# A change to a kernel

A Trainium2 kernel in raw Bass. Each change is traced through the code before it is run; then its result is given, and at the end why.

## The inputs

From the reference program:

~~~python
kernel_name = 'mk_adj_resnorm_d2_adj_r2_864c64'
~~~

The reference program's inputs, by name, type and shape:

~~~text
x: float32 [16, 512, 128]
adj: float32 [16, 512, 512]
L1_gnn_w_se: float32 [3, 128]
L1_gnn_b_se: float32 [3]
L1_gnn_conv1_w: float32 [128, 128, 1]
L1_gnn_bn1_g: float32 [128]
L1_gnn_bn1_b: float32 [128]
L1_gnn_bn1_m: float32 [128]
L1_gnn_bn1_v: float32 [128]
L1_gnn_conv2_w: float32 [128, 128, 17]
L1_gnn_bn2_g: float32 [128]
L1_gnn_bn2_b: float32 [128]
L1_gnn_bn2_m: float32 [128]
L1_gnn_bn2_v: float32 [128]
L1_gnn_w_msg: float32 [128, 128]
L1_gnn_b_msg: float32 [128]
L1_gnn_w_ih: float32 [384, 256]
L1_gnn_b_ih: float32 [384]
L1_gnn_w_hh: float32 [384, 128]
L1_gnn_b_hh: float32 [384]
~~~

## The kernel

This version passes the check below. Parts that the changes do not touch are left out, as marked.

~~~python
from contextlib import ExitStack
import numpy as np
import concourse.bass as bass
from concourse import mybir
F32 = mybir.dt.float32
F32R = mybir.dt.float32r
ALU = mybir.AluOpType
ACT = mybir.ActivationFunctionType
AX = mybir.AxisListType
B, N, D = 16, 512, 128
T = N // 128
SE = 3
TAPS = 17
PAD = TAPS // 2
HT = (TAPS + 1) // 2
HALF = N // 2
HW = HALF + PAD
EPS = 1e-5
MIN_NORM = 1e-15
MAX_NORM = 1.0 - 0.004
ARTANH_MAX = float(np.float32(1 - 1e-07))
SERIES_BELOW = 0.25
SERIES = [1.0 / (2 * k + 1) for k in range(8)]
(V_G1, V_B1, V_M1, V_V1, V_G2, V_B2, V_M2, V_V2, V_IR, V_IZ, V_IN, V_HR, V_HZ, V_HN, V_SE) = range(15)
N_VEC = 15
(C_MU, C_NU, C_AA, C_BA, C_CA, C_AB, C_BB, C_CB) = range(8)
(W_SC1, W_BI1, W_SC2, W_BI2, W_HR, W_HZ, W_N, W_HHN, W_NU, W_T1, W_T2, W_T3, W_T4) = range(13)
# ... lines 28 to 42 left out
def build(nc, x, adj_t, w_conv2, w_gru, w_small, vectors, b_msg, rows_const, ident_in, out):
    with ExitStack() as ctx:
        def sem(name):
            return ctx.enter_context(nc.semaphore(name))
        def sb(name, shape, dt=F32, where=ctx):
            return where.enter_context(nc.sbuf_tensor(name, shape, dt))
        def psum(name):
            return ctx.enter_context(nc.psum_tensor(name, [128, 512], F32))
        bank_a = [psum("bank_a0"), psum("bank_a1")]
        bank_c = psum("bank_c")
        bank_p = psum("bank_p")
        bank_x = psum("bank_x")
        bank_y = psum("bank_y")
# ... lines 56 to 58 left out
        adj_hi = sb("adj_hi", [128, T, N], F32R)
        adj_lo = sb("adj_lo", [128, T, N], F32R)
        conv_hi = sb("conv_hi", [128, 3, HT, 128], F32R)
        conv_lo = sb("conv_lo", [128, 3, HT, 128], F32R)
        gru_hi = sb("gru_hi", [128, 9, 128], F32R)
        gru_lo = sb("gru_lo", [128, 9, 128], F32R)
        small_hi = sb("small_hi", [128, 3, 128], F32R)
        small_lo = sb("small_lo", [128, 3, 128], F32R)
        ident = sb("ident", [128, 128])
        vec = sb("vec", [128, N_VEC])
# ... lines 69 to 75 stand in the diff
        xt = sb("xt", [128, T, 128])
        xt_hi = sb("xt_hi", [128, T, 128], F32R)
        xt_lo = sb("xt_lo", [128, T, 128], F32R)
        supp = sb("supp", [128, N])
        supp_sq = sb("supp_sq", [128, T, 128])
        ss = sb("ss", [128, T])
        norm0 = sb("norm0", [128, T])
# ... lines 83 to 86 left out
        y1 = sb("y1", [128, T, 128])
        st1 = sb("st1", [128, T, 6])
        mv1 = sb("mv1", [128, 3, T])
        ve1 = sb("ve1", [128, T])
# ... lines 91 to 94 left out
        x1t_lo = [sb(f"x1t_lo{i}", [128, N], F32R) for i in range(2)]
        h = sb("h", [128, 3, HW])
# ... lines 97 to 111 stand in the diff
        am_lo = sb("am_lo", [128, T, N], F32R)
        msg = sb("msg", [128, T, 128])
# ... lines 114 to 124 left out
        xc_hi = sb("xc_hi", [128, N], F32R)
        xc_lo = sb("xc_lo", [128, N], F32R)
# ... lines 127 to 135 left out
        y2 = sb("y2", [128, T, 128])
        st2 = sb("st2", [128, T, 6])
        mv2 = sb("mv2", [128, 3, T])
# ... lines 139 to 157 stand in the diff
        xr_dram = x.rearrange("b (t p) d -> b p t d", p=128)
        adj_dram = adj_t.rearrange("b (t p) i -> b p t i", p=128)
        out_dram = out.rearrange("b (t p) d -> b p t d", p=128)
        def row_of(dram, b):
            return dram[b] if isinstance(b, int) else dram[bass.ds(b, 1)].rearrange("a p t d -> (a p) t d")
        def cast_r(ap):
            return ap
# ... lines 165 to 199 stand in the diff
                store(n - 3, 0)
                load(n + 1, 0)
                store(n - 2, 1)
            load(B - 1, 1)
            for b in range(B - 4, B):
                store(b, b % 2)
            for par in range(2):
# ... lines 207 to 223 stand in the diff
                pool.tensor_tensor(xt[:], x_rows[par][:], a_all, ALU.mult).then_inc(S["xt_done"], 1)
                pool.tensor_tensor(xt_hi[:], x_rows[par][:], a_all, ALU.mult).then_inc(S["xt_hi_done"], 1)
                pool.wait_ge(S["xt_done"], n + 1)
                pool.wait_ge(S["xt_hi_done"], n + 1)
                pool.tensor_tensor(xt_lo[:], xt[:], xt_hi[:].bitcast(F32), ALU.subtract).then_inc(S["xt_lo_done"], 1)
            def adj_low(n, par):
                for t in range(T):
                    pool.wait_ge(S["adj_hi_done"], at(n, T, t + 1))
                    pool.tensor_tensor(adj_lo[:, t, :], adj_sb[par][:, t, :], adj_hi[:, t, :].bitcast(F32),
# ... lines 233 to 239 stand in the diff
                pool.wait_ge(S["nn_done"], t + 1)
                pool.tensor_tensor(xd[:], x1t[par][:], nn[:], ALU.subtract).then_inc(S["xd_done"], 1)
# ... lines 242 to 277 stand in the diff
                    act.wait_ge(S["supp_mm"], n)
                for t in range(T):
# ... lines 280 to 286 stand in the diff
                    act.activation(supp_sq[:, t, :], bank_x[:, t * 128:(t + 1) * 128], ACT.Square,
                                   accum_out=ss[:, t:t + 1]).then_inc(S["ss_done"], 1)
            def front_tanh(n):
                act.wait_ge(S["norm_done"], n + 1)
                act.activation(th[:], norm[:], ACT.Tanh).then_inc(S["th_done"], 1)
            def front_x1t(n, par):
                act.wait_ge(S["x1t_mm"], n + 1)
                act.activation(x1t_hi[par][:], bank_x[:], ACT.Copy)
                act.activation(x1t[par][:], bank_x[:], ACT.Copy).then_inc(S["x1t_out"], 1)
                act.activation(x1_bias[:], bank_x[:], ACT.Identity, bias=der[:, W_BI2:W_BI2 + 1]
                               ).then_inc(S["x1t_out"], 1)
# ... lines 298 to 329 left out
            def main_exp(b, t):
                act.wait_ge(S["dist_mm"], at(b, T, t + 1))
                act.activation(e[:, t, :], bank_a[t % 2][:], ACT.Exp, scale=2.0).then_inc(S["exp_done"], 1)
            def main_amhi(b, t):
                act.wait_ge(S["am_done"], at(b, T, t + 1))
                act.activation(am_hi[:, t, :], e[:, t, :], ACT.Copy).then_inc(S["amhi_done"], 1)
            def main_conv_hi(b):
                act.wait_ge(S["cv_done"], b + 1)
                act.activation(xc_hi[:], cv[:], ACT.Relu).then_inc(S["xc_hi_done"], 1)
# ... lines 339 to 386 stand in the diff
            def small(ins):
                steps[0] += 1
                ins.then_inc(S["small_step"], 1)
                dve.wait_ge(S["small_step"], steps[0])
            for buf in (h, h_hi, h_lo):
# ... lines 392 to 460 stand in the diff
                dve.wait_ge(S["norm_done"], n + 1)
                dve.reciprocal(rnorm[:], norm[:]).then_inc(S["rnorm_done"], 1)
                dve.wait_ge(S["rnorm_done"], n + 1)
                dve.wait_ge(S["th_done"], n + 1)
                dve.scalar_tensor_tensor(fac[:], th[:], MAX_NORM, rnorm[:], ALU.min, ALU.mult).then_inc(S["fac_done"], 1)
            def front_y1(n, par):
                dve.wait_ge(S["fac_done"], n + 1)
                for t in range(T):
                    dve.scalar_tensor_tensor(y1[:, t, :], bank_x[:, t * 128:(t + 1) * 128], fac[:, t:t + 1],
                                             x_rows[par][:, t, :], ALU.mult, ALU.add).then_inc(S["y1_done"], 1)
            def stats(y, st, mv, ve, b, y_sem, y_per, st_sem, mv_sem, ve_sem):
# ... lines 472 to 484 left out
            def front_x1(n, par):
                if not (isinstance(n, int) and n < 2):
                    dve.wait_ge(S["y2_done"], n - 1)
                dve.wait_ge(S["pow_v1"], n + 1)
                for t in range(T):
                    dve.tensor_scalar(x1_rows[par][:, t, :], y1[:, t, :], mv1[:, 0, t:t + 1], rstd1[:, t:t + 1],
                                      ALU.subtract, ALU.mult).then_inc(S["x1_done"], 1)
# ... lines 492 to 501 left out
                dve.tensor_tensor(un[:], bank_p[:], un[:], ALU.add).then_inc(S["npre_done"], 1)
            def tail_o(t):
                dve.wait_ge(S["xd_done"], t + 1)
                dve.wait_ge(S["tz_done"], t + 1)
                dve.scalar_tensor_tensor(xd[:], tz[:], 1.0, xd[:], ALU.add, ALU.mult).then_inc(S["gate_done"], 1)
                dve.wait_ge(S["gate_done"], t + 1)
                dve.scalar_tensor_tensor(o[:], xd[:], 0.5, nn[:], ALU.mult, ALU.add).then_inc(S["o_done"], 1)
            def tail_y2(t, par):
                dve.wait_ge(S["out_mm"], t + 1)
                dve.tensor_tensor(y2[:], bank_w[:].rearrange("p (t d) -> p t d", t=T), x1_rows[par][:], ALU.add
# ... lines 512 to 524 stand in the diff
                dve.wait_ge(S["hhi_done"], b + 1)
                dve.tensor_tensor(h_lo[:, 0:2, :], h[:, 0:2, :], h_hi[:, 0:2, :].bitcast(F32), ALU.subtract
                                  ).then_inc(S["hlo_done"], 1)
                dve.tensor_tensor(h[:, 2, :], h[:, 0, :], h[:, 1, :], ALU.add).then_inc(S["hsum_done"], 1)
# ... lines 529 to 531 left out
                dve.tensor_tensor(h_lo[:, 2, :], h[:, 2, :], h_hi[:, 2, :].bitcast(F32), ALU.subtract
                                  ).then_inc(S["slo_done"], 1)
            def main_q(b):
                dve.wait_ge(S["smix_done"], b + 1)
                dve.scalar_tensor_tensor(q[:], bank_y[:], vec[:, V_SE:V_SE + 1], s_mix[:], ALU.add, ALU.mult
                                         ).then_inc(S["q_done"], 1)
                dve.wait_ge(S["q_done"], b + 1)
                dve.tensor_copy(q_hi[:], q[:]).then_inc(S["qhi_done"], 1)
            def main_dab(b):
                dve.wait_ge(S["qhi_done"], b + 1)
                dve.wait_ge(S["tatb_done"], at(b, 2, 2))
                dve.scalar_tensor_tensor(da[:], q_hi[:].bitcast(F32), rows[:, C_CA:C_CA + 1], ta[:], ALU.mult, ALU.add
                                         ).then_inc(S["da_done"], 1)
# ... lines 545 to 550 stand in the diff
            def main_msglo(b):
                dve.wait_ge(S["msg_hi_done"], b + 1)
                dve.scalar_tensor_tensor(msg_lo[:], msg[:], 0.0, msg_hi[:].bitcast(F32), ALU.max, ALU.subtract
                                         ).then_inc(S["msglo_done"], 1)
            def main_am(b, par, t):
                dve.wait_ge(S["exp_done"], at(b, T, t + 1))
                dve.tensor_tensor(e[:, t, :], e[:, t, :], adj_sb[par][:, t, :], ALU.mult).then_inc(S["am_done"], 1)
            def main_amlo(b, t):
                dve.wait_ge(S["amhi_done"], at(b, T, t + 1))
                dve.tensor_tensor(am_lo[:, t, :], e[:, t, :], am_hi[:, t, :].bitcast(F32), ALU.subtract
                                  ).then_inc(S["amlo_done"], 1)
            def main_conv(b):
# ... lines 563 to 566 left out
                for g in range(2):
                    ins = dve.scalar_tensor_tensor(zv[:, g, :], bank_p[:, 0:HALF], der[:, W_SC2:W_SC2 + 1],
# ... lines 569 to 571 left out
                dve.scalar_tensor_tensor(cv[:].rearrange("p (m g) -> p g m", g=2),
                                         bank_c[:].rearrange("p (g m) -> p g m", g=2), der[:, W_SC2:W_SC2 + 1],
                                         zv, ALU.mult, ALU.add).then_inc(S["cv_done"], 1)
            def main_conv_lo(b):
                dve.wait_ge(S["xc_hi_done"], b + 1)
                dve.scalar_tensor_tensor(xc_lo[:], cv[:], 0.0, xc_hi[:].bitcast(F32), ALU.max, ALU.subtract
                                         ).then_inc(S["xc_lo_done"], 1)
# ... lines 579 to 585 stand in the diff
                main_h(b)
                main_q(b)
                main_msgv(b)
                main_dab(b)
# ... lines 590 to 637 stand in the diff
                pe.matmul(out_ap, w_hi, v_hi, start=start, stop=False)
                pe.matmul(out_ap, w_lo, v_hi, start=False, stop=False)
                return pe.matmul(out_ap, w_hi, v_lo, start=False, stop=stop)
            def front_support(n):
# ... lines 642 to 648 stand in the diff
                pe.wait_ge(S["supp_out"], n + 1)
                for t in range(T):
                    last = pe.transpose(bank_x[:, t * 128:(t + 1) * 128], supp[:, t * 128:(t + 1) * 128], ident[:])
                last.then_inc(S["srow_mm"], 1)
            def front_x1t(n, par):
                for t in range(T):
                    pe.wait_ge(S["x1_done"], at(n, T, t + 1))
                    last = pe.transpose(bank_x[:, t * 128:(t + 1) * 128], x1_rows[par][:, t, :], ident[:])
                last.then_inc(S["x1t_mm"], 1)
            def tail_rows(t):
                pe.wait_ge(S["o_done"], t + 1)
                for k in range(T):
                    last = pe.transpose(bank_w[:, k * 128:(k + 1) * 128], o[:, k * 128:(k + 1) * 128], ident[:])
                last.then_inc(S["out_mm"], 1)
            def conv_part(b, p, which):
# ... lines 664 to 667 left out
                for s in range(HT):
                    last = pe.matmul(out_ap, w[:, p, s, :], v[:, sig, s:s + HALF],
                                     start=which == 0 and s == 0, stop=which == 2 and s == HT - 1)
                return last
            def dist(b, t):
                pe.matmul(bank_a[t % 2][:], da[:, t * 128:(t + 1) * 128], db[:], start=True, stop=True
# ... lines 674 to 680 stand in the diff
                pe.wait_ge(S["x1t_lo_done"], b + 1)
                passes(bank_x[:], small_hi[:, 0, :], small_lo[:, 0, :], xh[:], xl[:]).then_inc(S["conv1_done"], 1)
# ... lines 683 to 689 stand in the diff
                    pe.wait_ge(S["msgv_done"], b)
                for k in range(T):
# ... lines 692 to 722 stand in the diff
                conv_part(b, 0, 1)
                conv_part(b, 0, 2).then_inc(S["conv2_done"], 1)
# ... lines 725 to 761 stand in the diff
    import concourse.bacc as _bacc
# ... lines 763 to 793 left out
~~~

## The check

Each version is built for the chip and then run in the instruction-level simulator with its race detector on. The run must end, and the outputs must be finite and agree with the reference within bounds. A version can fail by a data race, a semaphore race, a deadlock, NaN or inf, wrong values, a read of memory that it has not written, or a refusal by the build. The simulator fills memory that was never written with NaN and refuses most reads of bytes that still belong to an earlier tile.

## Change 1, to the kernel above

~~~diff
--- before.py
+++ after.py
@@ -69,7 +69,6 @@
         rows = sb("rows", [128, 8])
         der = sb("der", [128, 13])
         bmsg = sb("bmsg", [128, T, 128])
-        half_pow = sb("half_pow", [128, T])
         neg_half_pow = sb("neg_half_pow", [128, T])
         art = sb("art", [128, (B + 1) * T])
         x_rows = [sb(f"x_rows{i}", [128, T, 128]) for i in range(2)]
@@ -97,15 +96,18 @@
         h_hi = sb("h_hi", [128, 3, HW], F32R)
         h_lo = sb("h_lo", [128, 3, HW], F32R)
         x1_bias = sb("x1_bias", [128, N])
+        sm = [sb(f"sm{i}", [128, B * T]) for i in range(8)]
+        pow_half = sb("pow_half", [128, B * T])
+        nbias2 = sb("nbias2", [128, T])
         prep = ExitStack()
-        CH = 4
-        NB = B * T // CH
-        x_all = [sb(f"x_all{c}", [128, NB, 128], where=prep) for c in range(CH)]
+        EARLY = 2
+        CHUNKS = [(2, 6), (6, 11), (11, B)]
+        x_all = [sb(f"x_all{c}", [128, (b1 - b0) * T, 128], where=prep) for c, (b0, b1) in enumerate(CHUNKS)]
+        x_sq = [sb(f"x_sq{i}", [128, T, 128], where=prep) for i in range(EARLY)]
         w2_st = sb("w2_st", [128, TAPS, 128], where=prep)
         filt = sb("filt", [128, 2, HT, 128], where=prep)
         gru_st = sb("gru_st", [128, 9, 128], where=prep)
         small_st = sb("small_st", [128, 3, 128], where=prep)
-        sm = [sb(f"sm{i}", [128, B * T], where=prep) for i in range(8)]
         prep.close()
         e = sb("e", [128, T, N])
         am_hi = sb("am_hi", [128, T, N], F32R)
@@ -139,19 +141,19 @@
         ve2 = sb("ve2", [128, T])
         rstd2 = sb("rstd2", [128, T])
         y_out = [sb(f"y_out{i}", [128, T, 128]) for i in range(2)]
-        names = """prep_x0 prep_x1 prep_x2 prep_x3 prep_w2 prep_gru prep_small prep_vec adj_in0 adj_in1
+        names = """prep_x0 prep_x1 prep_x2 prep_rows prep_ident prep_bmsg prep_w2 prep_gru prep_small prep_vec adj_in0 adj_in1
             x_in0 x_in1 stored0 stored1
-            sq_done ssum_done small_step root_done ln_done ln_ready art_done pool_const pad_done
-            vec_step vec_eps vec_pow vec_done filt_done wsplit_hi wsplit_lo
+            sq_early sq_done ssum_early ssum_done ss_ready small_step root_done ln_done ln_ready art_done pool_const pad_done
+            vec_step vec_eps vec_pow vec_done filt_done filt_split conv_hi_done gru_hi_done small_lo_done conv_lo_done gru_lo_done
             xt_done xt_hi_done xt_lo_done adj_hi_done adj_lo_done pow_ns pow_v1 pow_v2 xd_done
             conv1_done se_done msg_mm ghn_mm conv_p1 conv2_done dist_mm supp_mm srow_mm out_mm nmp_mm
             r_mm z_mm n_mm x1t_mm
-            tr_done tz_done h_done smix_done nn_done msg_hi_done ghn_done tatb_done exp_done
+            tr_done tz_done h_done smix_done small_hi_done nn_done msg_hi_done ghn_done tatb_done exp_done
             supp_out ss_done th_done xc_hi_done nm_hi_done x1t_out
             un_done npre_done hhi_done hlo_done hsum_done shi_done slo_done q_done qhi_done da_done dadb_done
             msgv_done msglo_done gate_done o_done am_done amhi_done amlo_done norm_done rnorm_done fac_done
             y1_done st1_done mv1_done ve1_done x1_done cz_done cv_done xc_lo_done
-            y2_done st2_done mv2_done ve2_done out_done nm_lo_done x1t_lo_done""".split()
+            y2_done st2_done mv2_done ve2_done nb2_done out_done nm_lo_done x1t_lo_done""".split()
         S = {n: sem(n) for n in names}
         def at(b, per, k):
             return b * per + k
@@ -165,35 +167,34 @@
         block = ctx.enter_context(nc.Block())
         @block.sync
         def _(sp):
-            def load_x(b, par, turn):
+            def load_x(b, par):
                 sp.dma_start(x_rows[par][:], row_of(xr_dram, b)).then_inc(S[f"x_in{par}"], 16)
-            def load_adj(b, par, turn):
+            def load_adj(b, par):
                 sp.dma_start(adj_sb[par][:], row_of(adj_dram, b)).then_inc(S[f"adj_in{par}"], 16)
             def load(n, par):
                 sp.wait_ge(S["y1_done"], at(n - 2, T, T))
-                load_x(n, par, None)
+                load_x(n, par)
                 sp.wait_ge(S["am_done"], at(n - 2, T, T))
                 sp.wait_ge(S["adj_lo_done"], at(n - 2, T, T))
-                load_adj(n, par, None)
+                load_adj(n, par)
             def store(b, par):
                 sp.wait_ge(S["out_done"], at(b, T, T))
                 sp.dma_start(row_of(out_dram, b), y_out[par][:]).then_inc(S[f"stored{par}"], 16)
-            x_chunks = x.rearrange("(c b) (t p) d -> c p (b t) d", c=CH, p=128)
             sp.dma_start(vec[:], vectors).then_inc(S["prep_vec"], 16)
-            sp.dma_start(rows[:], rows_const).then_inc(S["prep_vec"], 16)
-            for c in range(CH):
-                sp.dma_start(x_all[c][:], x_chunks[c]).then_inc(S[f"prep_x{c}"], 16)
-                if c == 0:
-                    sp.dma_start(small_st[:], w_small).then_inc(S["prep_small"], 16)
-                    sp.dma_start(w2_st[:], w_conv2).then_inc(S["prep_w2"], 16)
-            sp.dma_start(ident[:], ident_in).then_inc(S["prep_vec"], 16)
+            sp.dma_start(rows[:], rows_const).then_inc(S["prep_rows"], 16)
+            load_x(0, 0)
+            load_x(1, 1)
+            load_adj(0, 0)
+            sp.dma_start(small_st[:], w_small).then_inc(S["prep_small"], 16)
+            sp.dma_start(w2_st[:], w_conv2).then_inc(S["prep_w2"], 16)
+            sp.dma_start(ident[:], ident_in).then_inc(S["prep_ident"], 16)
+            sp.dma_start(gru_st[:], w_gru).then_inc(S["prep_gru"], 16)
             sp.dma_start(bmsg[:], b_msg.rearrange("(a c d) -> a c d", a=1, c=1).to_broadcast([128, T, 128])
-                         ).then_inc(S["prep_vec"], 16)
-            load_x(0, 0, None)
-            load_adj(0, 0, None)
-            sp.dma_start(gru_st[:], w_gru).then_inc(S["prep_gru"], 16)
-            load_x(1, 1, None)
-            load_adj(1, 1, None)
+                         ).then_inc(S["prep_bmsg"], 16)
+            for c, (b0, b1) in enumerate(CHUNKS):
+                sp.dma_start(x_all[c][:], x[b0:b1].rearrange("b (t p) d -> p (b t) d", p=128)
+                             ).then_inc(S[f"prep_x{c}"], 16)
+            load_adj(1, 1)
             load(2, 0)
             with sp.Fori(3, B - 1, 2) as n:
                 load(n, 1)
@@ -207,17 +208,21 @@
                 sp.wait_ge(S[f"stored{par}"], 16 * (B // 2))
         @block.gpsimd
         def _(pool):
-            pool.memset(half_pow[:], 0.5).then_inc(S["pool_const"], 1)
+            pool.memset(pow_half[:], 0.5).then_inc(S["pool_const"], 1)
             pool.memset(neg_half_pow[:], -0.5).then_inc(S["pool_const"], 1)
             pool.wait_ge(S["pool_const"], 2)
             pool.wait_ge(S["vec_eps"], 2)
             pool.tensor_tensor(der[:, W_T3:W_T3 + 2], der[:, W_T1:W_T1 + 2], neg_half_pow[:, 0:2], ALU.pow
                                ).then_inc(S["vec_pow"], 1)
+            def roots(part, b0, b1):
+                pool.wait_ge(S["ss_ready"], part)
+                c = slice(b0 * T, b1 * T)
+                pool.tensor_tensor(sm[1][:, c], sm[0][:, c], pow_half[:, c], ALU.pow).then_inc(S["root_done"], 1)
             def xt_split(n, par, turn):
                 pool.wait_ge(S[f"x_in{par}"], turn)
-                if isinstance(n, int) and n == 0:
-                    pool.wait_ge(S["art_done"], 1)
-                else:
+                if isinstance(n, int):
+                    pool.wait_ge(S["art_done"], 1 if n < EARLY else 2)
+                if not (isinstance(n, int) and n == 0):
                     pool.wait_ge(S["supp_mm"], n)
                 a = art[:, n * T:(n + 1) * T] if isinstance(n, int) else art[:, bass.ds(n * T, T)]
                 a_all = a.unsqueeze(2).to_broadcast([128, T, 128])
@@ -233,7 +238,7 @@
                                        ALU.subtract).then_inc(S["adj_lo_done"], 1)
             def front_pows(n):
                 pool.wait_ge(S["ss_done"], at(n, T, T))
-                pool.tensor_tensor(norm0[:], ss[:], half_pow[:], ALU.pow).then_inc(S["pow_ns"], 1)
+                pool.tensor_tensor(norm0[:], ss[:], pow_half[:, 0:T], ALU.pow).then_inc(S["pow_ns"], 1)
                 pool.wait_ge(S["ve1_done"], n + 1)
                 pool.tensor_tensor(rstd1[:], ve1[:], neg_half_pow[:], ALU.pow).then_inc(S["pow_v1"], 1)
             def tail_xd(t, par):
@@ -242,36 +247,44 @@
             def tail_pow(t):
                 pool.wait_ge(S["ve2_done"], t + 1)
                 pool.tensor_tensor(rstd2[:], ve2[:], neg_half_pow[:], ALU.pow).then_inc(S["pow_v2"], 1)
-            def step(b, par, first=False, last=False, in_turn=None):
+            def step(b, par, first=False, front=True, ahead=None):
                 n, t = b + 1, b - 1
-                if not last:
-                    xt_split(n, 1 - par, in_turn)
                 if not first:
                     tail_xd(t, 1 - par)
-                if not last:
-                    adj_low(n, 1 - par)
+                if front:
                     front_pows(n)
+                if ahead is not None:
+                    xt_split(b + 2, par, ahead)
                 if not first:
                     tail_pow(t)
+                if ahead is not None:
+                    adj_low(b + 2, par)
+            roots(1, 0, EARLY)
+            adj_low(0, 0)
             xt_split(0, 0, 16)
-            adj_low(0, 0)
             front_pows(0)
-            step(0, 0, first=True, in_turn=16)
-            with pool.Fori(1, B - 1, 2) as b:
-                step(b, 1, in_turn=8 * b + 24)
-                step(b + 1, 0, in_turn=8 * b + 24)
-            step(B - 1, 1, last=True)
+            xt_split(1, 1, 16)
+            adj_low(1, 1)
+            roots(2, EARLY, B)
+            step(0, 0, first=True, ahead=32)
+            with pool.Fori(1, B - 3, 2) as b:
+                step(b, 1, ahead=8 * b + 24)
+                step(b + 1, 0, ahead=8 * b + 40)
+            step(B - 3, 1, ahead=16 * (B // 2))
+            step(B - 2, 0)
+            step(B - 1, 1, front=False)
             tail_xd(B - 1, 1)
             tail_pow(B - 1)
         @block.scalar
         def _(act):
-            for c in range(CH):
-                act.wait_ge(S[f"prep_x{c}"], 16)
-                act.activation(x_all[c][:], x_all[c][:], ACT.Square).then_inc(S["sq_done"], 1)
-            act.wait_ge(S["ssum_done"], CH + 1)
-            act.activation(sm[1][:], sm[0][:], ACT.Sqrt).then_inc(S["root_done"], 1)
-            act.wait_ge(S["ln_ready"], 1)
-            act.activation(sm[5][:], sm[4][:], ACT.Ln).then_inc(S["ln_done"], 1)
+            act.wait_ge(S["x_in0"], 16)
+            act.activation(x_sq[0][:], x_rows[0][:], ACT.Square).then_inc(S["sq_early"], 1)
+            act.wait_ge(S["x_in1"], 16)
+            act.activation(x_sq[1][:], x_rows[1][:], ACT.Square).then_inc(S["sq_early"], 1)
+            def logs(part, b0, b1):
+                act.wait_ge(S["ln_ready"], part)
+                c = slice(b0 * T, b1 * T)
+                act.activation(sm[5][:, c], sm[4][:, c], ACT.Ln).then_inc(S["ln_done"], 1)
             def adj_high(n, par, turn):
                 act.wait_ge(S[f"adj_in{par}"], turn)
                 if not (isinstance(n, int) and n == 0):
@@ -280,7 +293,7 @@
                     act.activation(adj_hi[:, t, :], adj_sb[par][:, t, :], ACT.Copy).then_inc(S["adj_hi_done"], 1)
             def front_support(n):
                 act.wait_ge(S["supp_mm"], n + 1)
-                act.activation(supp[:], bank_y[:], ACT.Copy).then_inc(S["supp_out"], 1)
+                act.activation(supp[:], bank_p[:], ACT.Copy).then_inc(S["supp_out"], 1)
             def front_squares(n):
                 act.wait_ge(S["srow_mm"], n + 1)
                 for t in range(T):
@@ -339,48 +352,79 @@
             def main_nm_hi(b):
                 act.wait_ge(S["nmp_mm"], b + 1)
                 act.activation(nm_hi[:], bank_y[:], ACT.Copy).then_inc(S["nm_hi_done"], 1)
-            def step(b, par, first=False, last=False, in_turn=None):
+            def tail_out(t, par, stored):
+                act.wait_ge(S["nb2_done"], t + 1)
+                if stored is not None:
+                    act.wait_ge(S[f"stored{par}"], stored)
+                for k in range(T):
+                    act.activation(y_out[par][:, k, :], y2[:, k, :], ACT.Identity, bias=nbias2[:, k:k + 1],
+                                   scale=rstd2[:, k:k + 1]).then_inc(S["out_done"], 1)
+            def step(b, par, first=False, front=True, ahead=None, stored=None):
                 n, t = b + 1, b - 1
                 if not first:
                     tail_rz(t)
                 main_h(b)
                 main_mix(b)
-                if not last:
-                    adj_high(n, 1 - par, in_turn)
                 if not first:
                     tail_n(t)
                 main_tab(b)
                 main_msg(b)
                 main_ghn(b)
+                if front:
+                    front_support(n)
                 main_exp(b, 0)
                 main_exp(b, 1)
-                if not last:
-                    front_support(n)
+                if front:
+                    front_squares(n)
+                main_amhi(b, 0)
+                main_amhi(b, 1)
                 main_exp(b, 2)
                 main_exp(b, 3)
-                if not last:
-                    front_squares(n)
-                for k in range(T):
-                    main_amhi(b, k)
-                if not last:
+                if front:
                     front_tanh(n)
+                main_amhi(b, 2)
+                main_amhi(b, 3)
+                if first:
+                    logs(2, EARLY, B)
                 main_conv_hi(b)
                 main_nm_hi(b)
-                if not last:
+                if front:
                     front_x1t(n, 1 - par)
+                if ahead is not None:
+                    adj_high(b + 2, par, ahead)
+                if not first:
+                    tail_out(t, 1 - par, stored)
+            logs(1, 0, EARLY)
             adj_high(0, 0, 16)
+            act.wait_ge(S["prep_small"], 16)
+            act.activation(small_hi[:], small_st[:], ACT.Copy).then_inc(S["small_hi_done"], 1)
+            act.wait_ge(S["filt_split"], 1)
+            act.activation(conv_hi[:, 1:3, :, :], filt[:], ACT.Copy).then_inc(S["conv_hi_done"], 1)
+            act.activation(conv_hi[:, 0, :, :], w2_st[:, 0:TAPS:2, :], ACT.Copy).then_inc(S["conv_hi_done"], 1)
+            act.wait_ge(S["prep_gru"], 16)
+            act.activation(gru_hi[:], gru_st[:], ACT.Copy).then_inc(S["gru_hi_done"], 1)
+            for c in range(len(CHUNKS)):
+                act.wait_ge(S[f"prep_x{c}"], 16)
+                act.activation(x_all[c][:], x_all[c][:], ACT.Square).then_inc(S["sq_done"], 1)
+                if c == 0:
+                    front_support(0)
+                    front_squares(0)
+                    front_tanh(0)
             act.wait_ge(S["vec_done"], 1)
-            front_support(0)
-            front_squares(0)
-            front_tanh(0)
             front_x1t(0, 0)
-            step(0, 0, first=True, in_turn=16)
-            with act.Fori(1, B - 1, 2) as b:
-                step(b, 1, in_turn=8 * b + 24)
-                step(b + 1, 0, in_turn=8 * b + 24)
-            step(B - 1, 1, last=True)
+            adj_high(1, 1, 16)
+            step(0, 0, first=True, ahead=32)
+            step(1, 1, ahead=32)
+            step(2, 0, ahead=48)
+            with act.Fori(3, B - 3, 2) as b:
+                step(b, 1, ahead=8 * b + 24, stored=8 * b - 8)
+                step(b + 1, 0, ahead=8 * b + 40, stored=8 * b - 8)
+            step(B - 3, 1, ahead=16 * (B // 2), stored=8 * (B - 3) - 8)
+            step(B - 2, 0, stored=8 * (B - 3) - 8)
+            step(B - 1, 1, front=False, stored=8 * (B - 1) - 8)
             tail_rz(B - 1)
             tail_n(B - 1)
+            tail_out(B - 1, 1, 8 * (B - 1) - 8)
         @block.vector
         def _(dve):
             steps = [0]
@@ -392,69 +436,70 @@
                 v = buf[:] if buf is h else buf[:].bitcast(F32)
                 dve.memset(v[:, :, 0:PAD // 2], 0.0)
                 dve.memset(v[:, :, PAD // 2 + HALF:HW], 0.0).then_inc(S["pad_done"], 1)
-            dve.wait_ge(S["prep_vec"], 64)
+            dve.wait_ge(S["prep_vec"], 16)
+            dve.wait_ge(S["prep_rows"], 16)
             dve.tensor_scalar(der[:, W_T1:W_T1 + 1], vec[:, V_V1:V_V1 + 1], EPS, None, ALU.add).then_inc(S["vec_eps"], 1)
             dve.tensor_scalar(der[:, W_T2:W_T2 + 1], vec[:, V_V2:V_V2 + 1], EPS, None, ALU.add).then_inc(S["vec_eps"], 1)
+            def roots_in(part, b0, b1):
+                c = slice(b0 * T, b1 * T)
+                dve.tensor_scalar(sm[0][:, c], sm[0][:, c], MIN_NORM * MIN_NORM, None, ALU.max
+                                  ).then_inc(S["ss_ready"], 1)
+            def log_in(part, b0, b1):
+                c = slice(b0 * T, b1 * T)
+                dve.wait_ge(S["root_done"], part)
+                small(dve.tensor_scalar(sm[2][:, c], sm[1][:, c], MIN_NORM, None, ALU.max))
+                small(dve.tensor_scalar(sm[3][:, c], sm[2][:, c], ARTANH_MAX, None, ALU.min))
+                small(dve.tensor_scalar(sm[6][:, c], sm[3][:, c], -1.0, 1.0, ALU.mult, ALU.add))
+                small(dve.reciprocal(sm[6][:, c], sm[6][:, c]))
+                dve.tensor_scalar(sm[7][:, c], sm[3][:, c], SERIES_BELOW, None, ALU.is_lt)
+                dve.scalar_tensor_tensor(sm[4][:, c], sm[3][:, c], 1.0, sm[6][:, c], ALU.add, ALU.mult
+                                         ).then_inc(S["ln_ready"], 1)
+                dve.wait_ge(S["ln_ready"], part)
+                small(dve.tensor_tensor(sm[3][:, c], sm[3][:, c], sm[3][:, c], ALU.mult))
+                small(dve.tensor_scalar(sm[6][:, c], sm[3][:, c], SERIES[-1], None, ALU.mult))
+                for k in SERIES[-2:0:-1]:
+                    small(dve.scalar_tensor_tensor(sm[6][:, c], sm[6][:, c], k, sm[3][:, c], ALU.add, ALU.mult))
+                small(dve.tensor_scalar(sm[6][:, c], sm[6][:, c], SERIES[0], None, ALU.add))
+                small(dve.reciprocal(sm[2][:, c], sm[2][:, c]))
+            def art_out(part, b0, b1):
+                c = slice(b0 * T, b1 * T)
+                dve.wait_ge(S["ln_done"], part)
+                small(dve.scalar_tensor_tensor(sm[5][:, c], sm[5][:, c], 0.5, sm[2][:, c], ALU.mult, ALU.mult))
+                small(dve.tensor_tensor(sm[6][:, c], sm[6][:, c], sm[5][:, c], ALU.subtract))
+                small(dve.tensor_tensor(sm[6][:, c], sm[6][:, c], sm[7][:, c], ALU.mult))
+                dve.tensor_tensor(art[:, c], sm[5][:, c], sm[6][:, c], ALU.add).then_inc(S["art_done"], 1)
+            for i in range(EARLY):
+                dve.wait_ge(S["sq_early"], i + 1)
+                dve.tensor_reduce(sm[0][:, i * T:(i + 1) * T], x_sq[i][:], AX.X, ALU.add).then_inc(S["ssum_early"], 1)
+            dve.wait_ge(S["ssum_early"], EARLY)
+            roots_in(1, 0, EARLY)
             small(dve.tensor_tensor(der[:, W_HR:W_HR + 2], vec[:, V_IR:V_IR + 2], vec[:, V_HR:V_HR + 2], ALU.add))
             small(dve.tensor_scalar(der[:, W_HR:W_HR + 2], der[:, W_HR:W_HR + 2], 0.5, None, ALU.mult))
             small(dve.tensor_scalar(der[:, W_HHN:W_HHN + 1], vec[:, V_HN:V_HN + 1], 0.5, None, ALU.mult))
             small(dve.tensor_tensor(der[:, W_NU:W_NU + 1], vec[:, V_SE:V_SE + 1], rows[:, C_MU:C_MU + 1], ALU.mult))
             small(dve.tensor_tensor(der[:, W_NU:W_NU + 1], der[:, W_NU:W_NU + 1], rows[:, C_NU:C_NU + 1], ALU.add))
+            log_in(1, 0, EARLY)
+            art_out(1, 0, EARLY)
             dve.wait_ge(S["vec_pow"], 1)
             for k, (g, bb, m, sc, bi) in enumerate(((V_G1, V_B1, V_M1, W_SC1, W_BI1), (V_G2, V_B2, V_M2, W_SC2, W_BI2))):
                 small(dve.tensor_tensor(der[:, sc:sc + 1], vec[:, g:g + 1], der[:, W_T3 + k:W_T3 + k + 1], ALU.mult))
                 small(dve.tensor_tensor(der[:, bi:bi + 1], vec[:, m:m + 1], der[:, sc:sc + 1], ALU.mult))
-                small(dve.tensor_tensor(der[:, bi:bi + 1], vec[:, bb:bb + 1], der[:, bi:bi + 1], ALU.subtract))
-            dve.engine_nop().then_inc(S["vec_done"], 1) if False else dve.tensor_copy(
-                der[:, W_N:W_N + 1], vec[:, V_IN:V_IN + 1]).then_inc(S["vec_done"], 1)
-            def sums(c):
-                dve.wait_ge(S["sq_done"], c + 1)
-                dve.tensor_reduce(sm[0][:, c * NB:(c + 1) * NB], x_all[c][:], AX.X, ALU.add).then_inc(S["ssum_done"], 1)
-            sums(0)
-            dve.wait_ge(S["prep_small"], 16)
-            small(dve.tensor_copy(small_hi[:], small_st[:]))
-            dve.tensor_tensor(small_lo[:], small_st[:], small_hi[:].bitcast(F32), ALU.subtract).then_inc(S["wsplit_lo"], 1)
-            sums(1)
+                ins = dve.tensor_tensor(der[:, bi:bi + 1], vec[:, bb:bb + 1], der[:, bi:bi + 1], ALU.subtract)
+            ins.then_inc(S["vec_done"], 1)
             dve.wait_ge(S["prep_w2"], 16)
             even = w2_st[:, 0:TAPS:2, :]
             odd = w2_st[:, 1:TAPS:2, :]
             dve.tensor_tensor(filt[:, 0, 0:HT - 1, :], odd, even[:, 0:HT - 1, :], ALU.subtract)
             dve.tensor_scalar(filt[:, 0, HT - 1, :], even[:, HT - 1, :], -1.0, None, ALU.mult)
             dve.tensor_tensor(filt[:, 1, 1:HT, :], odd, even[:, 1:HT, :], ALU.subtract)
-            small(dve.tensor_scalar(filt[:, 1, 0, :], even[:, 0, :], -1.0, None, ALU.mult))
-            dve.tensor_copy(conv_hi[:, 0, :, :], even)
-            small(dve.tensor_copy(conv_hi[:, 1:3, :, :], filt[:]))
-            sums(2)
-            dve.tensor_tensor(conv_lo[:, 0, :, :], even, conv_hi[:, 0, :, :].bitcast(F32), ALU.subtract)
-            dve.tensor_tensor(conv_lo[:, 1:3, :, :], filt[:], conv_hi[:, 1:3, :, :].bitcast(F32), ALU.subtract
-                              ).then_inc(S["wsplit_lo"], 1)
-            sums(3)
-            dve.wait_ge(S["ssum_done"], CH)
-            dve.tensor_scalar(sm[0][:], sm[0][:], MIN_NORM * MIN_NORM, None, ALU.max).then_inc(S["ssum_done"], 1)
-            dve.wait_ge(S["root_done"], 1)
-            small(dve.reciprocal(sm[2][:], sm[1][:]))
-            small(dve.tensor_tensor(sm[2][:], sm[0][:], sm[2][:], ALU.mult))
-            small(dve.tensor_tensor(sm[2][:], sm[1][:], sm[2][:], ALU.add))
-            small(dve.tensor_scalar(sm[2][:], sm[2][:], 0.5, MIN_NORM, ALU.mult, ALU.max))
-            small(dve.tensor_scalar(sm[3][:], sm[2][:], ARTANH_MAX, None, ALU.min))
-            small(dve.tensor_scalar(sm[6][:], sm[3][:], -1.0, 1.0, ALU.mult, ALU.add))
-            small(dve.reciprocal(sm[6][:], sm[6][:]))
-            small(dve.scalar_tensor_tensor(sm[4][:], sm[3][:], 1.0, sm[6][:], ALU.add, ALU.mult))
-            dve.tensor_scalar(sm[7][:], sm[3][:], SERIES_BELOW, None, ALU.is_lt).then_inc(S["ln_ready"], 1)
-            small(dve.tensor_tensor(sm[3][:], sm[3][:], sm[3][:], ALU.mult))
-            small(dve.tensor_scalar(sm[6][:], sm[3][:], SERIES[-1], None, ALU.mult))
-            for c in SERIES[-2:0:-1]:
-                small(dve.scalar_tensor_tensor(sm[6][:], sm[6][:], c, sm[3][:], ALU.add, ALU.mult))
-            small(dve.tensor_scalar(sm[6][:], sm[6][:], SERIES[0], None, ALU.add))
-            small(dve.reciprocal(sm[2][:], sm[2][:]))
-            dve.wait_ge(S["ln_done"], 1)
-            small(dve.scalar_tensor_tensor(sm[5][:], sm[5][:], 0.5, sm[2][:], ALU.mult, ALU.mult))
-            small(dve.tensor_tensor(sm[6][:], sm[6][:], sm[5][:], ALU.subtract))
-            small(dve.tensor_tensor(sm[6][:], sm[6][:], sm[7][:], ALU.mult))
-            dve.tensor_tensor(art[:, 0:B * T], sm[5][:], sm[6][:], ALU.add).then_inc(S["art_done"], 1)
-            dve.wait_ge(S["prep_gru"], 16)
-            small(dve.tensor_copy(gru_hi[:], gru_st[:]))
-            dve.tensor_tensor(gru_lo[:], gru_st[:], gru_hi[:].bitcast(F32), ALU.subtract).then_inc(S["wsplit_lo"], 1)
+            dve.tensor_scalar(filt[:, 1, 0, :], even[:, 0, :], -1.0, None, ALU.mult).then_inc(S["filt_split"], 1)
+            dve.wait_ge(S["small_hi_done"], 1)
+            dve.tensor_tensor(small_lo[:], small_st[:], small_hi[:].bitcast(F32), ALU.subtract).then_inc(S["small_lo_done"], 1)
+            dve.wait_ge(S["conv_hi_done"], 1)
+            dve.tensor_tensor(conv_lo[:, 1:3, :, :], filt[:], conv_hi[:, 1:3, :, :].bitcast(F32), ALU.subtract)
+            dve.wait_ge(S["conv_hi_done"], 2)
+            dve.tensor_tensor(conv_lo[:, 0, :, :], even, conv_hi[:, 0, :, :].bitcast(F32), ALU.subtract
+                              ).then_inc(S["conv_lo_done"], 1)
             def front_factor(n):
                 dve.wait_ge(S["pow_ns"], n + 1)
                 dve.tensor_scalar(norm[:], norm0[:], MIN_NORM, None, ALU.max).then_inc(S["norm_done"], 1)
@@ -512,13 +557,10 @@
                                   ).then_inc(S["y2_done"], 1)
             def tail_stats(t):
                 stats(y2, st2, mv2, ve2, t, "y2_done", 1, "st2_done", "mv2_done", "ve2_done")
-            def tail_out(t, par, stored):
+            def tail_bias(t):
                 dve.wait_ge(S["pow_v2"], t + 1)
-                if stored is not None:
-                    dve.wait_ge(S[f"stored{par}"], stored)
-                for k in range(T):
-                    dve.tensor_scalar(y_out[par][:, k, :], y2[:, k, :], mv2[:, 0, k:k + 1], rstd2[:, k:k + 1],
-                                      ALU.subtract, ALU.mult).then_inc(S["out_done"], 1)
+                dve.scalar_tensor_tensor(nbias2[:], mv2[:, 0, :], -1.0, rstd2[:], ALU.mult, ALU.mult
+                                         ).then_inc(S["nb2_done"], 1)
             def main_h(b):
                 dve.wait_ge(S["h_done"], b + 1)
                 dve.tensor_copy(h_hi[:, 0:2, :], h[:, 0:2, :]).then_inc(S["hhi_done"], 1)
@@ -545,6 +587,8 @@
                 dve.scalar_tensor_tensor(db[:], q_hi[:].bitcast(F32), rows[:, C_CB:C_CB + 1], tb[:], ALU.mult, ALU.add
                                          ).then_inc(S["dadb_done"], 1)
             def main_msgv(b):
+                if isinstance(b, int) and b == 0:
+                    dve.wait_ge(S["prep_bmsg"], 16)
                 dve.wait_ge(S["msg_mm"], b + 1)
                 dve.tensor_tensor(msg[:], bank_w[:].rearrange("p (t d) -> p t d", t=T), bmsg[:], ALU.add
                                   ).then_inc(S["msgv_done"], 1)
@@ -579,7 +623,7 @@
             def main_nm_lo(b):
                 dve.wait_ge(S["nm_hi_done"], b + 1)
                 dve.tensor_tensor(nm_lo[:], bank_y[:], nm_hi[:].bitcast(F32), ALU.subtract).then_inc(S["nm_lo_done"], 1)
-            def step(b, par, first=False, last=False, stored=None):
+            def step(b, par, first=False, front=True):
                 n, t = b + 1, b - 1
                 if not first:
                     tail_un(t)
@@ -590,48 +634,58 @@
                 if not first:
                     tail_o(t)
                 main_msglo(b)
-                for k in (0, 1):
-                    main_am(b, par, k)
-                for k in (0, 1):
-                    main_amlo(b, k)
-                for k in (2, 3):
-                    main_am(b, par, k)
-                for k in (2, 3):
-                    main_amlo(b, k)
-                if not last:
+                main_am(b, par, 0)
+                main_am(b, par, 1)
+                main_amlo(b, 0)
+                if front:
                     front_factor(n)
                     front_y1(n, 1 - par)
                     stats(y1, st1, mv1, ve1, n, "y1_done", T, "st1_done", "mv1_done", "ve1_done")
+                main_am(b, par, 2)
+                main_am(b, par, 3)
+                main_amlo(b, 1)
+                main_amlo(b, 2)
+                if front:
+                    front_x1(n, 1 - par)
+                main_amlo(b, 3)
+                if first:
+                    dve.wait_ge(S["ssum_done"], len(CHUNKS))
+                    art_out(2, EARLY, B)
                 main_conv(b)
                 if not first:
                     tail_y2(t, 1 - par)
-                if not last:
-                    front_x1(n, 1 - par)
                 main_conv_lo(b)
                 if not first:
                     tail_stats(t)
                 main_nm_lo(b)
-                if not last:
+                if front:
                     front_x1lo(n, 1 - par)
                 if not first:
-                    tail_out(t, 1 - par, stored)
-            front_factor(0)
-            front_y1(0, 0)
-            stats(y1, st1, mv1, ve1, 0, "y1_done", T, "st1_done", "mv1_done", "ve1_done")
-            front_x1(0, 0)
+                    tail_bias(t)
+            for c, (b0, b1) in enumerate(CHUNKS):
+                dve.wait_ge(S["sq_done"], c + 1)
+                dve.tensor_reduce(sm[0][:, b0 * T:b1 * T], x_all[c][:], AX.X, ALU.add).then_inc(S["ssum_done"], 1)
+                if c == 0:
+                    front_factor(0)
+                    front_y1(0, 0)
+                    stats(y1, st1, mv1, ve1, 0, "y1_done", T, "st1_done", "mv1_done", "ve1_done")
+                    front_x1(0, 0)
+            dve.wait_ge(S["ssum_done"], len(CHUNKS))
+            roots_in(2, EARLY, B)
             front_x1lo(0, 0)
+            dve.wait_ge(S["gru_hi_done"], 1)
+            dve.tensor_tensor(gru_lo[:], gru_st[:], gru_hi[:].bitcast(F32), ALU.subtract).then_inc(S["gru_lo_done"], 1)
+            log_in(2, EARLY, B)
             step(0, 0, first=True)
-            step(1, 1)
-            step(2, 0)
-            with dve.Fori(3, B - 1, 2) as b:
-                step(b, 1, stored=8 * b - 8)
-                step(b + 1, 0, stored=8 * b - 8)
-            step(B - 1, 1, last=True, stored=16 * ((B - 4) // 2 + 1))
+            with dve.Fori(1, B - 1, 2) as b:
+                step(b, 1)
+                step(b + 1, 0)
+            step(B - 1, 1, front=False)
             tail_un(B - 1)
             tail_o(B - 1)
             tail_y2(B - 1, 1)
             tail_stats(B - 1)
-            tail_out(B - 1, 1, 16 * ((B - 3) // 2 + 1))
+            tail_bias(B - 1)
         @block.tensor
         def _(pe):
             def passes(out_ap, w_hi, w_lo, v_hi, v_lo, start=True, stop=True):
@@ -642,7 +696,7 @@
                 pe.wait_ge(S["xt_lo_done"], n + 1)
                 for t in range(T):
                     pe.wait_ge(S["adj_lo_done"], at(n, T, t + 1))
-                    last = passes(bank_y[:], xt_hi[:, t, :], xt_lo[:, t, :], adj_hi[:, t, :], adj_lo[:, t, :],
+                    last = passes(bank_p[:], xt_hi[:, t, :], xt_lo[:, t, :], adj_hi[:, t, :], adj_lo[:, t, :],
                                   start=t == 0, stop=t == T - 1)
                 last.then_inc(S["supp_mm"], 1)
             def front_rows(n):
@@ -674,7 +728,7 @@
                           ).then_inc(S["dist_mm"], 1)
             def gate(out_ap, g, src, v_hi, v_lo, start, stop):
                 return passes(out_ap, gru_hi[:, 3 * src + g, :], gru_lo[:, 3 * src + g, :], v_hi, v_lo, start, stop)
-            def step(b, par, first=False, last=False):
+            def step(b, par, first=False, front=True):
                 n, t = b + 1, b - 1
                 xh, xl = x1t_hi[par], x1t_lo[par]
                 pe.wait_ge(S["x1t_out"], at(b, 2, 2))
@@ -683,7 +737,9 @@
                 if not first:
                     pe.wait_ge(S["nm_lo_done"], b)
                 passes(bank_y[:], small_hi[:, 1, :], small_lo[:, 1, :], xh[:], xl[:]).then_inc(S["se_done"], 1)
-                if not first:
+                if first:
+                    pe.wait_ge(S["gru_lo_done"], 1)
+                else:
                     pe.wait_ge(S["ghn_done"], b)
                 gate(bank_v[:], 2, 0, xh[:], xl[:], True, True).then_inc(S["ghn_mm"], 1)
                 if not first:
@@ -692,31 +748,31 @@
                     tile = slice(k * 128, (k + 1) * 128)
                     ins = passes(bank_w[:, tile], xh[:, tile], xl[:, tile], small_hi[:, 2, :], small_lo[:, 2, :])
                 ins.then_inc(S["msg_mm"], 1)
-                pe.wait_ge(S["hhi_done"], b + 1)
+                if front:
+                    if not first:
+                        pe.wait_ge(S["npre_done"], b)
+                    front_support(n)
+                pe.wait_ge(S["hlo_done"], b + 1)
                 conv_part(b, 1, 0)
                 conv_part(b, 1, 1)
-                pe.wait_ge(S["hlo_done"], b + 1)
+                pe.wait_ge(S["dadb_done"], b + 1)
+                if not first:
+                    pe.wait_ge(S["tr_done"], b)
+                dist(b, 0)
+                if not first:
+                    pe.wait_ge(S["tz_done"], b)
+                dist(b, 1)
+                if front:
+                    pe.wait_ge(S["h_done"], b + 1)
+                    front_rows(n)
                 conv_part(b, 1, 2)
                 conv_part(b, 2, 0)
-                pe.wait_ge(S["dadb_done"], b + 1)
-                if not first:
-                    pe.wait_ge(S["tr_done"], b)
-                dist(b, 0)
-                if not first:
-                    pe.wait_ge(S["tz_done"], b)
-                dist(b, 1)
-                pe.wait_ge(S["q_done"], b + 1)
-                if not last:
-                    front_support(n)
                 for k in (2, 3):
                     pe.wait_ge(S["exp_done"], at(b, T, k - 1))
                     dist(b, k)
                 conv_part(b, 2, 1)
-                if not last:
-                    pe.wait_ge(S["h_done"], b + 1)
-                    front_rows(n)
                 conv_part(b, 2, 2)
-                if not first:
+                if not front:
                     pe.wait_ge(S["npre_done"], b)
                 pe.wait_ge(S["slo_done"], b + 1)
                 conv_part(b, 0, 0)
@@ -725,37 +781,39 @@
                 if not first:
                     pe.wait_ge(S["msgv_done"], b + 1)
                     tail_rows(t)
+                pe.wait_ge(S["q_done"], b + 1)
                 pe.wait_ge(S["msglo_done"], b + 1)
                 for k in range(T):
                     pe.wait_ge(S["amlo_done"], at(b, T, k + 1))
                     ins = passes(bank_y[:], msg_hi[:, k, :], msg_lo[:, k, :], am_hi[:, k, :], am_lo[:, k, :],
                                  start=k == 0, stop=k == T - 1)
                 ins.then_inc(S["nmp_mm"], 1)
+                if front:
+                    front_x1t(n, 1 - par)
                 pe.wait_ge(S["exp_done"], at(b, T, 4))
                 gate(bank_a[0][:], 0, 0, xh[:], xl[:], True, False)
                 gate(bank_a[1][:], 1, 0, xh[:], xl[:], True, False)
                 pe.wait_ge(S["cv_done"], b + 1)
                 pe.wait_ge(S["xc_lo_done"], b + 1)
                 gate(bank_a[0][:], 0, 1, xc_hi[:], xc_lo[:], False, False)
-                if not last:
-                    front_x1t(n, 1 - par)
+                gate(bank_p[:], 2, 1, xc_hi[:], xc_lo[:], True, False)
                 gate(bank_a[1][:], 1, 1, xc_hi[:], xc_lo[:], False, False)
-                gate(bank_p[:], 2, 1, xc_hi[:], xc_lo[:], True, False)
                 pe.wait_ge(S["nm_lo_done"], b + 1)
                 gate(bank_a[0][:], 0, 2, nm_hi[:], nm_lo[:], False, True).then_inc(S["r_mm"], 1)
                 gate(bank_p[:], 2, 2, nm_hi[:], nm_lo[:], False, True).then_inc(S["n_mm"], 1)
                 gate(bank_a[1][:], 1, 2, nm_hi[:], nm_lo[:], False, True).then_inc(S["z_mm"], 1)
-            pe.wait_ge(S["prep_vec"], 64)
             front_support(0)
+            pe.wait_ge(S["prep_ident"], 16)
             front_rows(0)
             front_x1t(0, 0)
-            pe.wait_ge(S["wsplit_lo"], 3)
+            pe.wait_ge(S["small_lo_done"], 1)
+            pe.wait_ge(S["conv_lo_done"], 1)
             pe.wait_ge(S["pad_done"], 3)
             step(0, 0, first=True)
             with pe.Fori(1, B - 1, 2) as b:
                 step(b, 1)
                 step(b + 1, 0)
-            step(B - 1, 1, last=True)
+            step(B - 1, 1, front=False)
             tail_rows(B - 1)
 def kernel(**inputs):
     import numpy as _np
~~~

### Trace

1. The diff, in order.
   - `half_pow` goes and `pow_half` [128, 64] arrives. `sm` leaves the `prep` region. `x_all` becomes three chunks, `x_sq` is new, and `nbias2` is new.
   - Semaphores: prep loads are split by tensor, and `sq_early`, `ss_ready`, `nb2_done` and the weight-split names are added.
   - SP: loads reordered, semaphores per tensor.
   - Pool: `roots`, `xt_split`/`adj_low` run two batches ahead.
   - ACT: early squares, `logs`, weight casts, `tail_out` moved here, `front_support` reads `bank_p`.
   - DVE: prep chain in two parts, the `W_N` copy removed, `tail_bias`, step order changed.
   - PE: support goes to `bank_p`, `front_x1t` and the gates reordered, waits moved.

2. Space reuse. `x_all` is 14 batches × 2048 B = 28672 B, and `x_sq` adds 4096 B, so `w2_st`, `filt` and `gru_st` keep their old offsets (`gru_st` from 50688). Can a step-0 write hit staging data still being read? DVE finishes the chunk sums and waits `ssum_done` ≥ 3 before `front_x1lo(0,0)`, and PE step 0 waits `x1t_lo_done` ≥ 1, `small_lo_done` and `conv_lo_done`. The remaining late reader is `gru_lo` from `gru_st`. PE waits `gru_lo_done` before the ghn gate but after `se_done`, so ACT's mix write could overlap it in time. Where the mix buffer lies is in left-out lines, so this stays open as a possibility only.

3. Prep chain. `roots(1)` waits `ss_ready` ≥ 1, given by `roots_in(1, 0, EARLY)` after both early sums. `log_in(1)` waits `root_done` ≥ 1, `logs(1)` waits `ln_ready` ≥ 1, and `art_out(1)` waits `ln_done` ≥ 1. Each producer sits earlier on its own queue, without a cycle. The casts likewise: `filt_split` by DVE, then `conv_hi_done` 1 and 2 by ACT, then `conv_lo`. ACT reads `w2_st` only after `filt_split`, which follows DVE's `prep_w2` wait.

4. Second part. DVE `log_in(2)` needs `root_done` 2, so Pool must pass `adj_low(1,1)`, which needs `adj_hi_done` 5 to 8. ACT issues `adj_high(1,1,16)` after `front_x1t(0,0)`, which needs DVE `front_x1(0,0)`, placed in the c == 0 pass before. Step 0 is therefore reached. `logs(2)` waits `ln_ready` 2, already given before DVE's step 0.

5. The removed line `der[:, W_N:W_N + 1], vec[:, V_IN:V_IN + 1]` was the only printed writer of that column. Whether `tail_n` reads it is in the left-out lines, so nothing is concluded.

6. Turns on ACT and Pool. For n = b+2 the load count is 16·(n//2+1): b=0 gives 32, b=1 gives 32, b=2 gives 48, b=3 gives 8·3+24 = 48 for n=5, b=13 gives 128. All agree. Stores: t = b−1 needs 16·(t//2): b=3 gives 16 = 8·3−8, b=15 gives 112. These agree too.

7. PE on `bank_p`. Support n overwrites the previous n-gate sum, which DVE reads in `dve.tensor_tensor(un[:], bank_p[:], un[:], ALU.add)`; `pe.wait_ge(S["npre_done"], b)` covers it. The later write of `bank_p` by the convolution follows `front_rows`, whose `supp_out` wait covers the ACT read. `bank_y` before the message sum is covered by the added `q_done` wait. `conv_part(b, 1, 2)` still precedes `conv_part(b, 2, 0)`, so an opening flag in one bank would not fall into the other's group.

8. DVE step order. Old order: `main_conv`, `tail_y2(t)`, `front_x1(n)`. New order: `main_am` 2 and 3, `main_amlo` 1 and 2, then

   `front_x1(n, 1 - par)`

   then `main_amlo(b, 3)`, `main_conv(b)`, `tail_y2(t, 1 - par)`. What does `front_x1` wait for? The unchanged body says

   `if not (isinstance(n, int) and n < 2): dve.wait_ge(S["y2_done"], n - 1)`

   and `tail_y2` gives `.then_inc(S["y2_done"], 1)` once per call, on this same DVE queue. Does the count exist in time?

   - Step 0: n = 1 is an int below 2, so no wait. `first=True`, so no `tail_y2` either; `y2_done` stays 0.
   - First loop trip, `dve.Fori(1, B - 1, 2)`, b = 1: n = b + 1 is a loop value and not an int, so the wait is emitted with value 1. The only increment to 1 is `tail_y2(0)`, later in this same step.
   - Middle, b = 7: the wait is for 7, while only t = 0..5 have run, which gives 6. Short by one again.

   DVE executes its own stream in order, so it cannot reach `tail_y2` past the wait. The Trainium skill's hang page names an unsatisfiable set of semaphore waits as the usual cause of a kernel hang.

9. Could another engine supply the increment? All printed uses of `y2_done` are the `tail_y2` increment, the statistics wait and this one. PE's `out_mm` and ACT's work only feed `tail_y2`. The wait also guards something real: `x1_rows[1-par]` for n = 2 is slot 0, which `tail_y2(0)` still reads. So the order is wrong in substance as well as in count.

10. What happens around it at b = 1. DVE stops before `main_amlo(1, 3)`; PE stops in the message sum at `amlo_done` ≥ 8; ACT stops at `main_conv_hi(1)` on `cv_done`; Pool stops at `tail_pow(0)` if not before; SP stops at `store(0, 0)` on `out_done`. Nothing moves again.

11. Weighing. The stall in step 8 holds on every schedule, in the first loop trip, with all its lines printed. The items of steps 2 and 5 rest on unseen lines and are only possible. The forecast is a hang, with DVE waiting on `y2_done` for an increment behind it in its own queue.

Verdict before the run: it deadlocks (chance of passing: 3 in 100).

### Result

The version deadlocked.

~~~text
DeadlockException: Deadlock detected!
simulate(): machine quiescent with 37 timeline(s) still parked — deadlock:
  core 0 I-1293: parked on SemWait { wait: SyncWait { sync_type: semaphore, id: 208, ant_name: Some("y2_done"), wait_mode: sem_ge_reg, wait_value: None, wait_reg: Some("DVE_DVE___fori_1177_i_snap_1180") }, receive_overhead_ns: 11 }
  core 0 I-2022: parked on SemWait { wait: SyncWait { sync_type: semaphore, id: 196, ant_name: Some("amlo_done"), wait_mode: sem_ge_reg, wait_value: None, wait_reg: Some("PE_tmp_2019") }, receive_overhead_ns: 29 }
  core 0 I-2477: parked on SemWait { wait: SyncWait { sync_type: semaphore, id: 213, ant_name: Some("out_done"), wait_mode: sem_ge_reg, wait_value: None, wait_reg: Some("SP_tmp_99") }, receive_overhead_ns: 0 }
  core 0 I-256: parked on SemWait { wait: SyncW
~~~

## Trying a fix

Step 8 found it. In the message, DVE's I-1293 is parked on `y2_done`; the PE wait on `amlo_done` and the SP wait on `out_done` follow from it, as step 10 has it. The message is cut after I-256. `tail_y2` must precede `front_x1`.

~~~diff
--- before.py
+++ after.py
@@ -646,4 +646,6 @@
                 main_amlo(b, 1)
                 main_amlo(b, 2)
+                if not first:
+                    tail_y2(t, 1 - par)
                 if front:
                     front_x1(n, 1 - par)
@@ -653,6 +655,4 @@
                     art_out(2, EARLY, B)
                 main_conv(b)
-                if not first:
-                    tail_y2(t, 1 - par)
                 main_conv_lo(b)
                 if not first:
~~~

At b = 1, `tail_y2(0)` now supplies count 1 before `front_x1(2)` asks for it, and `front_x1` keeps its early place. The new early wait on `out_mm` needs PE at `tail_rows`, which precedes the `amlo_done` waits, so no cycle is seen. ACT's `h_done` follows its earlier read of `y2`. The main risk is a second fault in left-out lines, such as the `W_N` reader or staging reuse. Chance of passing: 80 in 100.

The patched version passed the check.

The run confirms that the moved `tail_y2` call removes the deadlock and that its earlier wait on `out_mm` closes no cycle; the patched version was not run on a chip. This is a cure: the increment and the read of `x1_rows` now come before the wait and the overwrite. In the patched order `front_x1` and `main_amlo(b, 3)` stand behind the wait for PE's `tail_rows`.

## Why change 1 failed

The rule comes from the code: a wait that stands, in one engine's stream, before the only increment that can bring its count can never be met. The Trainium skill's PSUM page calls the VectorE queue strict FIFO, so a chip would hang too (not run). Before the change, the call of `tail_y2` ahead of `front_x1` in each step that has both gave the count in time and let the read of the `x1_rows` slot come before its overwrite.

The trace in hindsight. The forecast was right, and by the right cause. Step 8 decided it: the wait for 1 at b = 1 against a count of 0. Step 10's stops for PE and SP agree with the message; its stops for ACT and Pool are not visible in the part printed. Step 8 overstates its source in one place: the hang page lists an unsatisfiable set of waits as one of three things that a hang usually indicates, not as the usual cause. Recounted: 28672 + 4096 = 32768 B, the turns 32, 32, 48, 48 and 128, the stores 16 and 112, and at b = 7 a need of 7 against 6. Step 7's account of the convolution's bank and the doubts of steps 2 and 5 rest on left-out lines. The patched version keeps the `gru_lo` code and also leaves the `W_N` copy out, and it passed, so the simulator raised nothing there.

To carry over. When calls are reordered on one engine, look for semaphore waits inside each helper whose place relative to the others has changed. Check, for the peeled steps and for the loop trips, that no wait needs an increment that stands behind it in the same stream, or one from another engine that itself waits for something behind it.
